# A change to a kernel

A Trainium2 kernel in raw Bass for eight cores. Each change is traced through the code before it is run; then its result is given, and at the end why.

## The inputs

From the reference program:

~~~python
kernel_name = 'mk_metaformer_d1_conv_nchw384_0df0a3'
~~~

The reference program's inputs, by name, type and shape, before any split over the cores:

~~~text
x: float32 [8, 384, 32, 32]
L0_conv_qkv_w: float32 [384, 1152]
L0_conv_qkv_b: float32 [1152]
L0_conv_proj_w: float32 [384, 384]
L0_conv_proj_b: float32 [384]
L0_conv_mlp_w1: float32 [2, 192]
L0_conv_mlp_b1: float32 [192]
L0_conv_mlp_w2: float32 [192, 8]
L0_conv_mlp_b2: float32 [8]
L0_ffn_W1: float32 [1536, 384]
L0_ffn_b1: float32 [1536]
L0_ffn_W2: float32 [384, 1536]
L0_ffn_b2: float32 [384]
~~~

## The kernel

This version passes the check below. Parts that the changes do not touch are left out, as marked.

~~~python
from contextlib import ExitStack
import concourse.bass as bass
from concourse import mybir
F32 = mybir.dt.float32
F16 = mybir.dt.float16
ALU = mybir.AluOpType
ACT = mybir.ActivationFunctionType
AX_X = mybir.AxisListType.X
P = 128
B, C, HT, WD = 8, 384, 32, 32
CORES = B
N = HT * WD
KC = C // P
HEADS = 8
D = C // HEADS
PAIRS = HEADS // 2
SEAT = P // 2
NT = N // P
RT = P // WD
HALF = N // 2
# ... lines 21 to 23 left out
FF = 4 * C
FK = FF // P
# ... lines 26 to 33 left out
PITCH = 2 * HT
PTS = 2 * HT * PITCH
ROW = (HT + NT * RT - RT - 1) * PITCH + WD
TCH = PTS // HALF
TDY = HALF // PITCH
# ... lines 39 to 43 left out
QH, QL, KH, KL = range(4)
FOLD = C // 2
BLOCK = 4
FOLD_TO = FOLD // 16
LOT = 6
LOTS = [[(0, r + n, c) for n in range(LOT)] for r in range(0, FK, LOT) for c in range(KC)]
LOTS += [[(1, r, c + n) for n in range(LOT // KC) for r in range(KC)] for c in range(0, FK, LOT // KC)]
SIGNS = (FK, FF // HALF * KC)
LOTS1 = sum(lot[0][0] == 0 for lot in LOTS)
LAST = UNITS - 1
def order(text):
    steps = []
    for word in text.split():
        kind = word.rstrip("0123456789.")
        steps.append((kind, *(int(n) for n in word[len(kind):].split(".") if n)))
# ... lines 59 to 84 left out
    norm1.1.1 norm1.1.2 rest1.1.1 fa5.0 rest1.1.2 fa6.0 fa7.0 fa8.0 fa9.0 fa10.0 fa11.0 fa0.1 fa1.1 fa2.1 fa3.1
    fa4.1 fa5.1 fa6.1 fa7.1 fa8.1 fa9.1 fa10.1 fa11.1""")
ACT_ORDER = order("""
    qk0.0 qk1.0 qk0.1 ct0 s0.1 e0.0 e0.2 qk1.1 e0.3 s0.4 e0.1 ct1 e0.5 e0.6 qk0.2 e0.4 e0.7 s1.1 e1.0 e1.2 e1.1
    qk1.2 s1.4 sums0 e1.3 e1.5 ct2 e1.4 qk0.3 e1.6 s2.1 e2.0 lift e1.7 e2.2 qk1.3 e2.3 s2.4 e2.1 ct3 e2.5 e2.4
    parts0 e2.6 e2.7 s3.1 sums1 e3.0 s3.4 e3.2 e3.1 sums2 e3.3 ct4 parts1 e3.5 e3.4 e3.7 e3.6 s4.1 e4.2 e4.0 s4.4
    sums3 e4.3 sign0.0 e4.1 sign0.1 sign0.2 sign0.3 sign0.4 sign0.5 e4.5 sign0.6 e4.4 ct5 sign0.7 e4.6 sign0.8 e4.7
    sign0.9 sign0.10 sign0.11 s5.1 e5.0 sums4 lot0 parts2 e5.2 lot1 e5.1 s5.4 lot2 e5.3 ct6 e5.5 lot3 lot4 e5.4
    parts3 e5.6 lot5 e5.7 s6.1 e6.0 e6.2 s6.4 e6.3 sums5 e6.1 sign1.0 sign1.1 e6.5 sign1.2 e6.4 sign1.3 ct7 parts4
    sign1.4 e6.6 sign1.5 sign1.6 sign1.7 sign1.8 split e6.7 s7.1 sums6 e7.2 e7.0 lot6 parts5 e7.1 s7.4 e7.3 parts6
    e7.5 e7.4 lot7 lot8 square1.0.0 e7.6 square1.0.1 square1.0.2 e7.7 lot9 sums7 lot10 lot11 var1.0 parts7 high1.0.0
    high1.0.1 high1.0.2 fa0.0 fa1.0 square1.1.0 square1.1.1 fa2.0 square1.1.2 fa3.0 fa4.0 var1.1 fa5.0 fa6.0 fa7.0
    high1.1.0 high1.1.1 high1.1.2 fa8.0 fa9.0 fa10.0 fa11.0 fa0.1 fa1.1 fa2.1 fa3.1 fa4.1 fa5.1 fa6.1 fa7.1 fa8.1
    fa9.1 fa10.1 fa11.1""")
POOL_ORDER = order("""
# ... lines 100 to 114 stand in the diff
    for step in FIRST + PE_ORDER + LATE:
        if step[0] not in WITH_TILE:
            continue
        small = step in (("ot", LAST), ("rb", LAST)) or step[0] in ("mean", "var", "rstd") and step[1:] == (1, 1)
        slot = RING + count[1] % 2 if small else count[0] % RING
        places[("qk", *step[1:]) if step[0] == "qkh" else step] = (slot, uses[slot])
        uses[slot] += 1
        count[small] += 1
    return places
PLACE = ring_places()
def metaformer(nc, x, qkv_w, qkv_b, proj_w, proj_b, mlp_w1, mlp_b1, mlp_w2, mlp_b2, W1, b1, W2, b2, live_in, out):
    x_v = x.rearrange("(k p) h w -> p k (h w)", p=P)
    out_v = out.rearrange("(k p) h w -> p k (h w)", p=P)
    tab = nc.dram_tensor("tab", (HEADS, PTS), F32, kind="Internal").ap()
    es = ExitStack()
    def sbuf(name, shape, dt=F32):
        return es.enter_context(nc.sbuf_tensor(name, shape, dt))
    def sem(name):
        return es.enter_context(nc.semaphore(name))
    with es:
        program(nc, sbuf, sem, es, x_v, out_v, tab, qkv_w, qkv_b, proj_w, proj_b, mlp_w1, mlp_b1, mlp_w2, mlp_b2,
                W1, b1, W2, b2, live_in)
def program(nc, sbuf, sem, es, x_v, out_v, tab, qkv_w, qkv_b, proj_w, proj_b, mlp_w1, mlp_b1, mlp_w2, mlp_b2,
            W1, b1, W2, b2, live_in):
    ident, mean_w = (sbuf(n, [P, P]) for n in ("ident", "mean_w"))
    idh = sbuf("idh", [P, P], F16)
    pick = sbuf("pick", [P, 2])
    eps = sbuf("eps", [P, 2])
    t = sbuf("t", [P, KC, N])
    xn = sbuf("xn", [P, 2, KC, N], F16)
    bias = sbuf("bias", [P, 2, 2, ROW])
    room = sbuf("room", [P, 7680])
    qk = sbuf("qk", [P, QBUF, 4, N], F16)
    v = sbuf("v", [P, NT, HEADS, SEAT])
    zp = sbuf("zp", [P, Z, 2, HALF])
    xo = sbuf("xo", [P, PAIRS, N])
    quot = sbuf("quot", [P, HALF])
    bv = quot[:, 0:C]
    std, rstd = (sbuf(n, [P, NT]) for n in ("std", "rstd"))
    cm = sbuf("cm", [P, 2, 2 * HT2])
    ct = sbuf("ct", [2 * HT2, 2, P], F16)
    rc, sums = (sbuf(n, [P, 2, HT2]) for n in ("rc", "sums"))
    qkb, qkb_in, qkb_cs = (sbuf(n, [P, 2 * PAIRS]) for n in ("qkb", "qkb_in", "qkb_cs"))
# ... lines 158 to 164 stand in the diff
    prod = [sbuf(f"prod{i}", [P, rows[i], GROUPS]) for i in range(2)]
    part = sbuf("part", [P, FK, FOLD_TO])
    rs, rm, live = ([sbuf(f"{n}{i}", [P, rows[i]]) for i in range(2)] for n in ("rs", "rm", "live"))
    gs, gm = ([sbuf(f"{n}{i}", [P, GROUPS]) for i in range(2)] for n in ("gs", "gm"))
    def f16(flat, cols):
        return flat.bitcast(F16).rearrange("p (k n) -> p k n", n=cols)
    QKC = 2 * HEADS * SEAT
    WC = QKC + C
    wh = f16(room[:, 0:KC * WC // 2], WC)
    wl = f16(room[:, KC * WC // 2:KC * WC], WC)
    wtmp = room[:, KC * WC:KC * (WC + 3 * C)].rearrange("p (k n) -> p k n", n=3 * C)
    raw_cols, cols = FK * C, (C, FF)
    raw = [room[:, 0:raw_cols].rearrange("p (k n) -> p k n", n=n) for n in cols]
    sg = [xn[:, :, :, :].rearrange("p s k n -> p (s k n)")[:, 0:raw_cols].rearrange("p (k n) -> p k n", n=n)
# ... lines 179 to 181 left out
    w2t = f16(room[:, PAIRS * C:PAIRS * C + FK * C // 2], C)
    made = bias[:, 1, :, :].rearrange("p h n -> p (h n)")
# ... lines 184 to 186 left out
    CH = 2 * HALF
# ... lines 188 to 191 left out
    tab_s = zp_flat[:, 4 * N:4 * N + 2 * HALF].rearrange("p (r n) -> p r n", r=2)
# ... lines 193 to 206 left out
    xs = [[zp_flat[:, KC * N + f * HALF:KC * N + (f + 1) * HALF] for f in range(2)],
          [room[:, PAIRS * C + FK * C // 2:raw_cols][:, 0:HALF]] * 2]
    fold = xn[:, :, :, :].rearrange("p s k n -> p (s k n)").bitcast(F32)[:, raw_cols // 2:raw_cols // 2 + BLOCK * FOLD]\
        .rearrange("p (k n) -> p k n", n=FOLD)
    y = bias[:, :, :, :].rearrange("p s h n -> p (s h n)")[:, 0:FK * N].rearrange("p (f k n) -> p k f n", f=2, n=HALF)
    y2 = xo
    NV = NT * HEADS * SEAT // HALF
    h = [(v_flat[:, n * HALF:(n + 1) * HALF] if n < NV else qk_flat[:, (n - NV) * HALF:(n - NV + 1) * HALF])
         .bitcast(F16).rearrange("p (s n) -> p s n", s=2) for n in range(2 * FK)]
    ring = [es.enter_context(nc.psum_tensor(f"ring{i}", [P, 2 * HALF], F32)) for i in range(RING)]
    acc = es.enter_context(nc.psum_tensor("acc", [P, 2, HALF], F32))
    tiles = [*ring, *(acc[:, f, :] for f in range(2))]
    ready = [sem(f"ready{i}") for i in range(len(tiles))]
    free = [sem(f"free{i}") for i in range(len(tiles))]
    names = ("iotas", "pads", "consts", "masks", "mlp_in", "mlp2_in", "wqkv_in", "qkb_in_s", "late_in", "flag_in",
             "coord", "hid_ready", "tab_ready", "tab_made", "tab_out", "lifted", "wh_ready", "wl_ready", "qkb_ready",
             "pool_added", "xc_ready", "sq_ready", "xs_ready", "sqs_ready", "rstd_ready", "folded", "xn_ready",
             "xh_ready", "xl_pool", "xl_dve", "qh_ready", "ones", "p_ready", "pv_done", "osb_ready", "sums_in",
             "rc_ready", "chain", "gsums", "signs", "idh_ready", "wp_pads", "wp_in", "wp_lifted", "wp_high", "wp_low",
# ... lines 226 to 232 stand in the diff
    pre_ready = [sem(f"pre_ready{i}") for i in range(2)]
    raw_in = [sem(f"raw_in{i}") for i in range(2)]
    bias_in = [sem(f"bias_in{p}") for p in range(PAIRS)]
    max_in = [sem(f"max_in{i}") for i in range(2)]
    def taken(eng, tile):
        slot, c = PLACE[tile]
        eng.wait_ge(free[slot], c + 1)
        if slot >= RING and c == 0:
            eng.wait_ge(S["osb_ready"], UNITS - 1 + slot - RING)
        return tiles[slot], ready[slot]
    def filled(eng, tile):
        slot, c = PLACE[tile]
        eng.wait_ge(ready[slot], c + 1)
        return tiles[slot], free[slot]
    def read(eng, tile):
        slot, c = PLACE[tile]
        eng.wait_ge(free[slot], c + 2)
    def backwards(a):
        return bass.AP(a.tensor, a.offset + a.shape[1] - 1, [list(a.ap[0]), [-1, a.shape[1]]])
    def half(f):
        return slice(f * HALF, (f + 1) * HALF)
    def unit(u):
        return u // 2, u % 2
    def seat(hh):
        return slice(hh * SEAT, (hh + 1) * SEAT)
    def rows_of(a, at, heads, lines):
        dims = [list(d) for d in a.ap]
        return bass.AP(a.tensor, a.offset + at, [*dims[:heads], [PITCH, lines], [1, WD]])
# ... lines 261 to 263 left out
    def score_bias(u, j):
        p, f = unit(u)
        return rows_of(bias[:, p % 2, :, :], (RT * j + (HT // 2) * (1 - f)) * PITCH, 2, HT // 2)
    def max_bias(u, hh, i):
        p, f = unit(u)
        return rows_of(bias[:, p % 2, hh, :], (HT - RT - RT * (HT2 * f + i)) * PITCH, 1, HT)
# ... lines 270 to 275 left out
    def remainder(eng, ops, ln, f, k, done):
        n = (2 * ln + f) * KC + k
        eng.wait_ge(S["xh_ready"], n + 1)
        ops.tensor_tensor(xn[:, 1, k, half(f)], xc[ln][:, k, half(f)], xn[:, 0, k, half(f)], ALU.subtract)\
            .then_inc(S[done], 1)
    FOLDS = FK // BLOCK * 5
# ... lines 282 to 295 left out
    def load_bias(eng, p, parts):
        for r in parts:
            src = bass.AP(tab.tensor, tab.offset + 2 * p * PTS + r * PITCH, [[1, WD], [PTS, 2], [1, ROW]])
            eng.dma_start(bias[r * WD:(r + 1) * WD, p % 2, :, :], src).then_inc(bias_in[p], 16)
    @block.sync
    def _(sp):
        def load_weights(i):
            if i < 2:
                if i == 1:
                    sp.wait_ge(S["signs"], FK)
                else:
                    for step in (("qk", 1, 3), ("v", NT // 2 - 1)):
                        read(sp, step)
                sp.wait_ge(max_in[1], 32 * (2 + i))
                sp.dma_start(raw[i], (W1, W2)[i].rearrange("(k p) n -> p k n", p=P)).then_inc(raw_in[i], 16)
                return
            sp.wait_ge(S["wp_pads"], 1)
            for hh in range(2):
                sp.dma_start(wp[SEAT * hh:SEAT * hh + D, :, :],
                             proj_w.rearrange("(p t d) n -> t d p n", t=2, d=D)[hh]).then_inc(S["wp_in"], 16)
        with nc.allow_non_contiguous_dma(reason="biases by partition"):
            for k in range(2):
                sp.dma_start(w1c[:, k, :], mlp_w1[k].rearrange("(a p) -> p a", a=2)).then_inc(S["mlp_in"], 16)
            sp.dma_start(b1c, mlp_b1.rearrange("(a p) -> p a", a=2)).then_inc(S["mlp_in"], 16)
            for k in range(KC):
                sp.dma_start(t[:, k, :], x_v[:, k, :]).then_inc(x_in[k], 16)
            sp.wait_ge(S["pads"], 2)
            sp.dma_start(w2p[:, :, 0:HEADS], mlp_w2.rearrange("(a p) n -> p a n", a=2)).then_inc(S["mlp2_in"], 16)
            for c in range(RT):
                sp.dma_start(b2c[c * 32:c * 32 + HEADS, :], mlp_b2.rearrange("(p a) -> p a", a=1))\
                    .then_inc(S["mlp2_in"], 16)
            sp.dma_start(wtmp, qkv_w.rearrange("(k p) n -> p k n", p=P)).then_inc(S["wqkv_in"], 16)
            sp.wait_ge(S["qkb_pads"], 1)
            for hh in range(2):
                at = qkv_b[hh * D:hh * D + 1]
                sp.dma_start(qkb_in[SEAT * hh:SEAT * hh + D, :],
                             bass.AP(at.tensor, at.offset, [[1, D], [2 * D, 2 * PAIRS]])).then_inc(S["qkb_in_s"], 16)
            sp.dma_start(bv, qkv_b[2 * C:3 * C].rearrange("(a n) -> a n", a=1).to_broadcast([P, C]))\
                .then_inc(S["bv_in"], 16)
            sp.wait_ge(S["tab_ready"], 2)
            for c in range(RT):
                sp.dma_start(tab.rearrange("h (r c n) -> c h r n", r=2, c=RT)[c], tab_s[c * 32:c * 32 + HEADS, :, :])\
                    .then_inc(S["tab_out"], 16)
            sp.wait_ge(S["tab_out"], 16 * RT)
            load_bias(sp, 0, range(RT // 2))
            load_bias(sp, 1, range(RT))
        with nc.allow_non_contiguous_dma(reason="biases by partition"):
            sp.dma_start(pb[:, :], proj_b.rearrange("(k p) -> p k", p=P)).then_inc(S["late_in"], 16)
            sp.dma_start(b1s[:, :], b1.rearrange("(k p) -> p k", p=P)).then_inc(S["late_in"], 16)
            sp.dma_start(b2s[:, :], b2.rearrange("(k p) -> p k", p=P)).then_inc(S["late_in"], 16)
            sp.dma_start(flag[:, :], live_in.to_broadcast([P, 1])).then_inc(S["flag_in"], 16)
        def next_bias(p):
            u = 2 * p - 3
            for j in range(NT):
                if (u, j) not in POOLED:
                    read(sp, ("s", u, j))
            sp.wait_ge(S["pool_added"], sum(at <= (u, NT - 1) for at in POOLED))
            load_bias(sp, p, range(RT))
        next_bias(2)
        load_weights(0)
# ... lines 356 to 366 stand in the diff
    def _(pool):
        nc.gpsimd.iota(steps_y[:, 0:PITCH], [[-1, PITCH]], base=HT - 1, channel_multiplier=0,
                       allow_small_or_imprecise_dtypes=True).then_inc(S["iotas"], 1)
        nc.gpsimd.memset(w2p, 0.0).then_inc(S["pads"], 1)
        nc.gpsimd.memset(b2c, 0.0).then_inc(S["pads"], 1)
        nc.gpsimd.memset(mean_w[:, :], 1.0 / C).then_inc(S["consts"], 1)
        nc.gpsimd.memset(eps[:, 0:1], 1e-6).then_inc(S["consts"], 1)
        nc.gpsimd.memset(eps[:, 1:2], 1e-5).then_inc(S["consts"], 1)
        nc.gpsimd.memset(qkb_in[:, :], 0.0).then_inc(S["qkb_pads"], 1)
        n = 0
        def shape(tile, base, pattern, step, fill=1.0, op=ALU.not_equal):
            nonlocal n
            if n:
                pool.wait_ge(S["masks"], n)
            nc.gpsimd.affine_select(out=tile, in_=tile, compare_op=op, fill=fill, base=base, pattern=pattern,
# ... lines 382 to 396 left out
        for s, (k, a) in enumerate(PARTS):
# ... lines 398 to 401 left out
            src, high, rest = weight_views(k, a)
            nc.gpsimd.tensor_tensor(rest, src, high, ALU.subtract).then_inc(S["wl_ready"], 1)
        pool.wait_ge(S["tab_made"], TCH)
        nc.gpsimd.memset(v[:, :, :, D:], 1.0).then_inc(S["ones"], 1)
        for i, g in enumerate((G1, G2)):
# ... lines 407 to 410 left out
        def fold_rows(i, block):
            nonlocal folds
            pool.wait_ge(raw_in[i], 16)
            at = slice(block * BLOCK, (block + 1) * BLOCK)
            src, n = raw[i].rearrange("p k (b n) -> p (k b) n", n=C)[:, at, :], FOLD
            while n >= FOLD_TO:
# ... lines 417 to 420 left out
                to = fold[:, :, 0:n] if n > FOLD_TO else part[:, at, :]
                nc.gpsimd.tensor_tensor(to, src[:, :, 0:n], src[:, :, n:2 * n], ALU.add).then_inc(S["folded"], 1)
                src, n, folds = fold, n // 2, folds + 1
        def clear_pads():
            for j in range(NT):
                if (3, j) not in POOLED:
                    read(pool, ("s", 3, j))
# ... lines 428 to 432 left out
            p, f = unit(u)
            pool.wait_ge(S["xo_high"], u + 1)
            nc.gpsimd.tensor_tensor(xo_parts[:, p, f, 1, :], quot[:, :], xo_parts[:, p, f, 0, :], ALU.subtract)\
                .then_inc(S["xo_low"], 1)
        def add_bias(u, j):
            read(pool, ("s", u, j))
            pool.wait_ge(bias_in[u // 2], 16 * RT)
            scores = lines(probs(u, j))
            nc.gpsimd.tensor_tensor(scores, scores, score_bias(u, j), ALU.add).then_inc(S["pool_added"], 1)
        def rest(ln, f, k):
            remainder(pool, nc.gpsimd, ln, f, k, "xl_pool")
        does = {"pads": clear_pads, "split": split_rest, "parts": quotients_rest, "s": add_bias, "fold": fold_rows,
                "rest": rest}
        for kind, *at in POOL_ORDER:
# ... lines 447 to 453 stand in the diff
    def _(pe):
        def table_chunk(c):
            pe.wait_ge(S["hid_ready"], c + 1)
            g = 32 * (c % RT)
            for a in range(2):
                last = nc.tensor.matmul(acc[g:g + 32, c // RT, :], w2p[:, a, :], hid[c][:, a, :], start=a == 0,
                                        stop=a == 1)
            last.then_inc(S["tab_made"], 1)
        def means(ln, f):
            buf, done = taken(pe, ("mean", ln, f))
            pe.wait_ge(S["xs_ready"], (2 * ln + f + 1) * (KC - 1))
            nc.tensor.matmul(buf[:, 0:HALF], mean_w[:, :], xs[ln][f], start=True, stop=True).then_inc(done, 1)
        def variances(ln, f):
            buf, done = taken(pe, ("var", ln, f))
            pe.wait_ge(S["sqs_ready"], (2 * ln + f + 1) * (KC - 1))
            for i in range(HT2):
                at = f * HALF + i * P
                last = nc.tensor.matmul(buf[:, i:i + 1], sq[ln][:, 0, at:at + P], mean_w[:, 0:1], start=True, stop=True)
            last.then_inc(done, 1)
        def spread_rstd(ln, f):
            buf, done = taken(pe, ("rstd", ln, f))
            pe.wait_ge(S["rstd_ready"], 2 * ln + f + 1)
            for i in range(HT2):
                c = f * HT2 + i
                last = nc.tensor.matmul(buf[:, i * P:(i + 1) * P], rstd[:, c:c + 1].to_broadcast([P, P]), ident[:, :],
                                        start=True, stop=True)
            last.then_inc(done, 1)
# ... lines 481 to 484 left out
        def project_qk(s, p, f):
            buf, done = taken(pe, ("qk", s, p)) if f == 0 else (tiles[PLACE["qk", s, p][0]], ready[PLACE["qk", s, p][0]])
            at = (s * PAIRS + p) * P
            for n, (w, x_s, k) in enumerate(terms):
# ... lines 489 to 494 left out
                last = nc.tensor.matmul(buf[:, half(f)], w[:, k, at:at + P], xn[:, x_s, k, half(f)],
                                        start=n == 0, stop=n == len(terms) - 1)
            if f == 1:
                last.then_inc(done, 1)
# ... lines 499 to 502 left out
        def project_v(n2):
            buf, done = taken(pe, ("v", n2))
# ... lines 505 to 508 left out
            for e in range(2):
                at = (2 * n2 + e) * P
                for n, (w, s, k) in enumerate(terms):
                    last = nc.tensor.matmul(buf[:, e * HALF:e * HALF + C], xn[:, s, k, at:at + P], w[:, k, QKC:WC],
                                            start=n == 0, stop=n == len(terms) - 1)
            last.then_inc(done, 1)
        def max_scores(u, n):
# ... lines 516 to 519 left out
            buf, done = taken(pe, ("m", u, n))
            at = N - (f * HT2 + i + 1) * P
            for e in range(2):
                last = nc.tensor.matmul(buf[:, half(e)], qk[seat(hh), p, QH, at:at + P], qk[seat(hh), p, KH, half(e)],
                                        start=True, stop=True)
            last.then_inc(done, 1)
        def turn_maxima(u):
            buf, done = taken(pe, ("ct", u))
            read(pe, ("m", u, NT - 1))
            nc.tensor.transpose(buf[0:2 * HT2, 0:P], cm[:, u % 2, :], ident[:, :]).then_inc(done, 1)
        def scores(u, j):
            p, f = unit(u)
            buf, done = taken(pe, ("s", u, j))
            if j == 0:
                for side in range(2):
                    read(pe, ("qk", side, p))
                pe.wait_ge(max_in[u % 2], 32 * (u // 2 + 1))
            for n, (keys, queries) in enumerate(((KH, QH), (KH, QL), (KL, QH))):
                for hh in range(2):
                    last = nc.tensor.matmul(buf[:, half(hh)], qk[seat(hh), p, keys, j * P:(j + 1) * P],
                                            qk[seat(hh), p, queries, half(1 - f)], start=n == 0, stop=n == 2)
            last.then_inc(done, 1)
        def values(u, j):
# ... lines 543 to 545 left out
            if first:
                if u == 0:
                    pe.wait_ge(S["ones"], 1)
                    pe.wait_ge(S["tab_ready"], 2)
                    read(pe, ("v", NT // 2 - 1))
                if u >= 2:
                    pe.wait_ge(S["osb_ready"], u - 1)
            for hh in range(2):
                last = nc.tensor.matmul(acc[SEAT * hh:SEAT * (hh + 1), f, :], v[:, j, 2 * p + hh, :],
                                        zp[:, (u * NT + j) % Z, hh, :], start=first, stop=last_one)
            last.then_inc(S["pv_done"], 1)
        def turn_sums(u):
            p, f = unit(u)
            buf, done = taken(pe, ("ot", u))
            pe.wait_ge(S["osb_ready"], u + 1)
            for i in range(HT2):
                last = nc.tensor.matmul(buf[:, 2 * i:2 * i + 2], xo[:, p, f * HALF + i:(f + 1) * HALF:HT2], pick[:, :],
                                        start=True, stop=True)
            last.then_inc(done, 1)
        def spread_sums(u):
            buf, done = taken(pe, ("rb", u))
            read(pe, ("ot", u)) if u == LAST else pe.wait_ge(S["rc_ready"], u + 1)
            for i in range(HT2):
                for hh in range(2):
                    last = nc.tensor.matmul(buf[SEAT * hh:SEAT * (hh + 1), i:HALF:HT2],
                                            rc[:, hh, i:i + 1].to_broadcast([P, SEAT]), ident[:, :],
                                            start=True, stop=True)
            last.then_inc(done, 1)
        def group_sums(i):
            buf, done = taken(pe, ("gsum", i))
            pe.wait_ge(S["gsums"], i + 1)
            nc.tensor.matmul(buf[:, 0:GROUPS], mean_w[:, :], gs[i][:, :], start=True, stop=True).then_inc(done, 1)
        def turn_lot(q):
            buf, done = taken(pe, ("lot", q))
# ... lines 580 to 584 left out
            for n, (_, r, c) in enumerate(LOTS[q]):
                last = nc.tensor.transpose(dst[:, n * P:(n + 1) * P], sg[i][:, r, c * P:(c + 1) * P], idh[:, :])
            last.then_inc(done, 1)
        def project_out(step, m, f, pairs):
            buf, done = taken(pe, (step, m, f))
# ... lines 590 to 592 left out
            for p in pairs:
                for n, (w, part) in enumerate(((wph, 0), (wpl, 0), (wph, 1))):
                    last = nc.tensor.matmul(buf[:, 0:HALF], w[:, p, m * P:(m + 1) * P], xo_parts[:, p, f, part, :],
                                            start=p == pairs[0] and n == 0, stop=p == pairs[-1] and n == 2)
            last.then_inc(done, 1)
# ... lines 598 to 601 left out
        def first_layer(o, f):
            buf, done = taken(pe, ("fa", o, f))
            if o == f == 0:
                read(pe, ("lot", LOTS1 - 1))
            for s in range(2):
                for k in range(KC):
                    if o == s == 0:
                        pe.wait_ge(S["xh_ready"], (2 + f) * KC + k + 1)
                    elif o == k == 0:
                        normalised(1, f)
                    last = nc.tensor.matmul(buf[:, 0:HALF], w1t[:, k, o * P:(o + 1) * P], xn[:, s, k, half(f)],
                                            start=s == 0 and k == 0, stop=s == 1 and k == KC - 1)
            last.then_inc(done, 1)
        def spread_max(s):
            buf, done = taken(pe, ("gam", s))
# ... lines 617 to 630 stand in the diff
        def keep_clock(n):
            for _ in range(n):
                nc.tensor.matmul(acc[:, 0, 0:P], mean_w[:, :], mean_w[:, :], start=True, stop=True)
        pe.wait_ge(S["consts"], 3)
        pe.wait_ge(S["mlp2_in"], 16 * (RT + 1))
        for c in range(TCH):
            table_chunk(c)
        for f in range(2):
            means(0, f)
        for f in range(2):
            variances(0, f)
        pe.wait_ge(S["masks"], 4)
        for f in range(2):
            spread_rstd(0, f)
        does = {"qkh": project_first, "qk": project_second, "v": project_v, "m": max_scores, "ct": turn_maxima, "s": scores, "pv": values,
                "ot": turn_sums, "rb": spread_sums, "gsum": group_sums, "lot": turn_lot, "pa": project_most,
                "pb": project_last, "fa": first_layer, "mean": means, "var": variances, "rstd": spread_rstd}
        for kind, *at in PE_ORDER:
            does[kind](*at)
# ... lines 650 to 658 stand in the diff
        def square(ln, f, k):
            if k < KC - 1:
                act.wait_ge(S["xc_ready"], (2 * ln + f) * (KC - 1) + k + 1)
            else:
                read(act, ("mean", ln, f))
            nc.scalar.activation(sq[ln][:, k, half(f)], xc[ln][:, k, half(f)], ACT.Square).then_inc(S["sq_ready"], 1)
        def deviation(ln, f):
            buf, done = filled(act, ("var", ln, f))
            nc.scalar.activation(std[:, f * HT2:(f + 1) * HT2], buf[:, 0:HT2], ACT.Sqrt, bias=eps[:, ln:ln + 1])\
                .then_inc(done, 1)
        def high_part(ln, f, k):
            if ln == 1 and k == 0:
                filled(act, ("lot", len(LOTS) - 1))
            if k < KC - 1:
                act.wait_ge(S["xn_ready"], (2 * ln + f) * (KC - 1) + k + 1)
            else:
                read(act, ("rstd", ln, f))
            nc.scalar.activation(xn[:, 0, k, half(f)], xc[ln][:, k, half(f)], ACT.Copy).then_inc(S["xh_ready"], 1)
        def qk_high(s, p):
            buf, _ = filled(act, ("qk", s, p))
# ... lines 679 to 681 left out
            nc.scalar.activation(qk[:, p, KH if s else QH, :], buf[:, :] if s else backwards(buf[:, :]),
                                 ACT.Identity, bias=qkb[:, c:c + 1]).then_inc(S["qh_ready"], 1)
        def maxima_out(u):
            buf, done = filled(act, ("ct", u))
# ... lines 686 to 689 left out
            read(act, ("ct", u))
            for hh in range(2):
                act.dma_start(qk[SEAT * hh + D:SEAT * hh + D + 1, p, QH, half(1 - f)],
                              ct[hh * HT2:(hh + 1) * HT2, u % 2, :]).then_inc(max_in[u % 2], 16)
        def scores_out(u, j):
            buf, done = filled(act, ("s", u, j))
            probs_free(act, u, j)
            nc.scalar.activation(probs(u, j), buf[:, :].rearrange("p (h n) -> p h n", h=2), ACT.Copy).then_inc(done, 1)
        def exponentials(u, j):
            if (u, j) in POOLED:
                act.wait_ge(S["pool_added"], POOLED.index((u, j)) + 1)
            else:
                read(act, ("s", u, j))
            nc.scalar.activation(probs(u, j), probs(u, j), ACT.Exp, scale=SCALE).then_inc(S["p_ready"], 1)
        def products_out(u):
            p, f = unit(u)
            act.wait_ge(S["pv_done"], (u + 1) * NT)
            nc.scalar.activation(backwards(xo[:, p, half(f)]), acc[:, f, :], ACT.Copy).then_inc(S["osb_ready"], 1)
            if u < LAST:
# ... lines 709 to 711 left out
                for hh in range(2):
                    row = xo[SEAT * hh + D:SEAT * hh + D + 1, p, half(f)]
                    act.dma_start(sums[:, hh, :], row.rearrange("o (t i) -> o t i", i=HT2)).then_inc(S["sums_in"], 16)
        def quotients_high(u):
            p, f = unit(u)
            read(act, ("rb", u))
            nc.scalar.activation(xo_parts[:, p, f, 0, :], quot[:, :], ACT.Copy).then_inc(S["xo_high"], 1)
        def lift_image():
            act.wait_ge(S["late_in"], 48)
            for m in range(KC):
                nc.scalar.activation(t[:, m, :], t[:, m, :], ACT.Identity, bias=pb[:, m:m + 1])\
# ... lines 723 to 727 left out
        def take_signs(i, n):
            act.wait_ge(S["chain"], 5 * (i + 1))
            if i == 1 and n == 0:
                filled(act, ("lot", LOTS1 - 1))
            r, part = divmod(n, SIGNS[i] // rows[i])
            at = slice(None) if i == 0 else half(part)
            nc.scalar.activation(sg[i][:, r, at], raw[i][:, r, at], ACT.Sign, bias=rm[i][:, r:r + 1],
                                 scale=live[i][:, r:r + 1]).then_inc(S["signs"], 1)
        def lot_out(q):
            buf, done = filled(act, ("lot", q))
            i, r, c = LOTS[q][0]
            dst = w1t[:, c, r * P:(r + LOT) * P] if i == 0 else \
                w2t[:, c:c + LOT // KC, :].rearrange("p c n -> p (c n)")
            nc.scalar.activation(dst, buf[:, :].bitcast(F16)[:, 0:LOT * P], ACT.Copy).then_inc(done, 1)
        def first_out(o, f):
            buf, done = filled(act, ("fa", o, f))
            if o == 0:
                for j in range(NT):
                    if (5 + 2 * f, j) not in POOLED:
                        read(act, ("s", 5 + 2 * f, j))
# ... lines 748 to 759 stand in the diff
            for k, a in parts:
                src, high, _ = weight_views(k, a)
                nc.scalar.activation(high, src, ACT.Copy, scale=WS).then_inc(S["wh_ready"], 1)
        for c in range(TCH):
            act.wait_ge(pre_ready[c % 2], c // 2 + 1)
            nc.scalar.activation(hid[c], pre[c].rearrange("p a y x -> p a (y x)"), ACT.Gelu).then_inc(S["hid_ready"], 1)
        for f in range(2):
            for k in range(KC):
                square(0, f, k)
        act.wait_ge(S["tab_out"], 16 * RT)
        load_bias(act, 0, range(RT // 2, RT))
        act.wait_ge(S["wqkv_in"], 16)
        high_weights(PARTS[0:KC])
        for f in range(2):
            deviation(0, f)
        for f in range(2):
            for k in range(KC):
                high_part(0, f, k)
        high_weights(PARTS[KC:])
        act.wait_ge(S["masks"], 2)
        nc.scalar.activation(idh[:, :], ident[:, :], ACT.Copy).then_inc(S["idh_ready"], 1)
        does = {"qk": qk_high, "ct": maxima_out, "s": scores_out, "e": exponentials, "sums": products_out,
                "sign": take_signs, "lot": lot_out, "fa": first_out, "square": square, "var": deviation,
                "high": high_part, "parts": quotients_high, "lift": lift_image, "split": split_weights}
        for kind, *at in ACT_ORDER:
            does[kind](*at)
        act.wait_ge(S["s_ready0"], 1)
        for f in range(2):
# ... lines 788 to 800 stand in the diff
            for k in range(KC):
                dve.wait_ge(x_in[k], 16) if ln == 0 else read(dve, ("pb", k, f))
                if k > 0:
                    n = (2 * ln + f) * (KC - 1) + k
                    if k > 1:
                        dve.wait_ge(S["xs_ready"], n - 1)
                    nc.vector.tensor_tensor(xs[ln][f], t[:, 0, half(f)] if k == 1 else xs[ln][f], t[:, k, half(f)],
                                            ALU.add).then_inc(S["xs_ready"], 1)
        def centred(ln, f, k):
            buf, done = filled(dve, ("mean", ln, f))
            nc.vector.tensor_tensor(xc[ln][:, k, half(f)], t[:, k, half(f)], buf[:, 0:HALF], ALU.subtract)\
                .then_inc(S["xc_ready"] if k < KC - 1 else done, 1)
        def square_sum(ln, f):
            for k in range(1, KC):
                n = (2 * ln + f) * (KC - 1) + k
# ... lines 816 to 818 left out
                nc.vector.tensor_tensor(sq[ln][:, 0, half(f)], sq[ln][:, 0, half(f)], sq[ln][:, k, half(f)], ALU.add)\
                    .then_inc(S["sqs_ready"], 1)
        def inverse(ln, f):
            read(dve, ("var", ln, f))
            at = slice(f * HT2, (f + 1) * HT2)
            nc.vector.reciprocal(rstd[:, at], std[:, at]).then_inc(S["rstd_ready"], 1)
        def normalise(ln, f, k):
            buf, done = filled(dve, ("rstd", ln, f))
            nc.vector.tensor_tensor(xc[ln][:, k, half(f)], xc[ln][:, k, half(f)], buf[:, 0:HALF], ALU.mult)\
# ... lines 828 to 830 left out
        def qk_rest(s, p):
            buf, done = filled(dve, ("qk", s, p))
# ... lines 833 to 838 left out
        def v_out(n2):
            buf, done = filled(dve, ("v", n2))
            if n2 == 0:
                dve.wait_ge(S["bv_in"], 16)
            for e in range(2):
                last = nc.vector.scalar_tensor_tensor(out=v[:, 2 * n2 + e, :, 0:D],
                                                      in0=buf[:, e * HALF:e * HALF + C].rearrange("p (h d) -> p h d", d=D),
                                                      scalar=1.0 / WS, in1=bv.rearrange("p (h d) -> p h d", d=D),
                                                      op0=ALU.mult, op1=ALU.add)
            last.then_inc(done, 1)
        def row_max(u, n):
# ... lines 850 to 853 left out
            buf, done = filled(dve, ("m", u, n))
# ... lines 855 to 858 left out
        def add_bias(u, j):
            buf, done = filled(dve, ("s", u, j))
# ... lines 861 to 863 left out
        def divide(u):
            p, f = unit(u)
            buf, done = filled(dve, ("rb", u))
            if u:
                dve.wait_ge(S["xo_low"], u)
            nc.vector.tensor_tensor(quot[:, :], xo[:, p, half(f)], buf[:, 0:HALF], ALU.mult).then_inc(done, 1)
        def inverse_sums(u):
# ... lines 871 to 874 left out
            buf, done = filled(dve, ("ot", u))
# ... lines 876 to 893 left out
        def group_means(i):
            g, shape = (G1, G2)[i], [P, rows[i], GROUPS]
            buf, done = filled(dve, ("gsum", i))
            nc.vector.tensor_scalar(gm[i][:, :], buf[:, 0:GROUPS], -float(C) / (g * cols[i]), None, ALU.mult)\
                .then_inc(done, 1)
            read(dve, ("gsum", i))
# ... lines 900 to 902 left out
        def residual(step, m, f):
            buf, done = filled(dve, (step, m, f))
            if step == "pa" and m == 0:
                dve.wait_ge(S["t_ready"], KC)
            if step == "pb":
                read(dve, ("pa", m, f))
            nc.vector.scalar_tensor_tensor(out=t[:, m, half(f)], in0=buf[:, 0:HALF], scalar=1.0 / WS,
                                           in1=t[:, m, half(f)], op0=ALU.mult, op1=ALU.add).then_inc(done, 1)
        def residual_most(m, f):
            residual("pa", m, f)
        def residual_last(m, f):
            residual("pb", m, f)
        def largest(src, s, n):
            nc.vector.tensor_reduce(out=am[:, s, n:n + 1], in_=src, axis=AX_X, op=ALU.max, apply_absolute_value=True)\
                .then_inc(S[f"max{s}"], 1)
        def scale_of(s, n):
            dve.wait_ge(S[f"max{s}"], n)
            nc.vector.tensor_reduce(out=am1[:, s:s + 1], in_=am[:, s, 0:n], axis=AX_X, op=ALU.max)\
                .then_inc(S[f"am{s}"], 1)
            buf, done = filled(dve, ("gam", s))
            nc.vector.tensor_reduce(out=gam[:, s:s + 1], in_=buf[:, 0:P], axis=AX_X, op=ALU.max).then_inc(done, 1)
            read(dve, ("gam", s))
            nc.vector.tensor_scalar(ge[:, s:s + 1], gam[:, s:s + 1], QEPS, 1.0 / QB, ALU.add, ALU.mult)\
                .then_inc(S[f"link{s}"], 1)
# ... lines 927 to 932 stand in the diff
            n = f * FK + k
            dve.wait_ge(S["g_ready"], n + 1)
            nc.vector.tensor_scalar(h[n][:, 0, :], y[:, k, f, :], CLIP, None, ALU.min).then_inc(S["hh_ready"], 1)
            dve.wait_ge(S["hh_ready"], n + 1)
            nc.vector.scalar_tensor_tensor(out=h[n][:, 1, :], in0=y[:, k, f, :], scalar=CLIP,
                                           in1=h[n][:, 0, :], op0=ALU.min, op1=ALU.subtract)\
                .then_inc(S["hl_ready"], 1)
        for w in (wh, wl):
            nc.vector.memset(w[:, :, 0:QKC].rearrange("p k (b d) -> p k b d", d=SEAT)[:, :, :, D:], 0.0)\
                .then_inc(S["coord"], 1)
        dve.wait_ge(S["iotas"], 1)
        nc.vector.tensor_scalar(steps_y[:, PITCH:], steps_y[:, 0:PITCH], 1.0 / (HT - 1), None, ALU.mult)\
            .then_inc(S["coord"], 1)
        dve.wait_ge(S["coord"], 3)
# ... lines 947 to 952 left out
        def lift(columns, parts):
            dve.wait_ge(S["wh_ready"], parts)
# ... lines 955 to 971 left out
        lift(slice(0, 2 * C), KC)
# ... lines 973 to 977 left out
        dve.wait_ge(S["qkb_ready"], 1)
        nc.vector.tensor_tensor(qkb[:, :], qkb_in[:, :], qkb_cs[:, :], ALU.add).then_inc(S["qkb_ready"], 1)
        for f in range(2):
            for k in range(KC):
                normalise(0, f, k)
            for k in range(1, KC):
                rest(0, f, k)
        lift(slice(2 * C, 3 * C), 2 * KC)
        def lift_weights():
            dve.wait_ge(S["wp_in"], 32)
            nc.vector.tensor_scalar(wp, wp, WS, None, ALU.mult).then_inc(S["wp_lifted"], 1)
        does = {"split": lift_weights, "qk": qk_rest, "v": v_out, "m": row_max, "s": add_bias, "ot": inverse_sums,
                "rb": divide, "gsum": group_means, "pa": residual_most, "pb": residual_last, "centre": centred,
                "norm": normalise, "rest": rest, "xs": channel_sum, "sq": square_sum, "rsum": row_sums,
# ... lines 992 to 1009 stand in the diff
            m, f = OUTS[n]
            tile = y2[:, m, half(f)]
            if step == "above":
                nc.vector.tensor_scalar(tile, tile, sc[:, 1:2], hi[:, 0:1], ALU.mult, ALU.min).then_inc(S["clipped"], 1)
            elif step == "below":
                dve.wait_ge(S["clipped"], OWN_OUTS.index(n) + 1)
                nc.vector.scalar_tensor_tensor(out=t[:, m, half(f)], in0=tile, scalar=lo[:, 0:1], in1=t[:, m, half(f)],
                                               op0=ALU.max, op1=ALU.add).then_inc(S["out_ready"], 1)
            else:
                dve.wait_ge(S["scaled"], SHARED_OUTS.index(n) + 1)
                nc.vector.tensor_scalar(tile, tile, hi[:, 0:1], lo[:, 0:1], ALU.min, ALU.max)\
                    .then_inc(S["shared_clipped"], 1)
_SHAPES = {"x": (C, HT, WD), "L0_conv_qkv_w": (C, 3 * C), "L0_conv_qkv_b": (3 * C,), "L0_conv_proj_w": (C, C),
           "L0_conv_proj_b": (C,), "L0_conv_mlp_w1": (2, MLP), "L0_conv_mlp_b1": (MLP,),
# ... lines 1024 to 1040 left out
~~~

## The check

Each version is built for the chip and then run in the instruction-level simulator with its race detector on. The run must end, and the outputs must be finite and agree with the reference within bounds. A version can fail by a data race, a semaphore race, a deadlock, NaN or inf, wrong values, a read of memory that it has not written, or a refusal by the build. The simulator fills memory that was never written with NaN and refuses most reads of bytes that still belong to an earlier tile. The race detector takes semaphore waits and drains, with what follows from them, as order. Queue order serves between TensorE's matmuls and transposes, except in the row-tile case below; on another engine it does not order a compute instruction's write after an earlier compute instruction's read, whatever the distance. It also counts as data races, when nothing orders them, two engines on one PSUM bank and 32-partition quadrant, reads included; two matmuls from different row tiles of one tiling mode into one bank and quadrant; and two Pool instructions in which different Q7 cores both read or both write the same 16 partitions, the cores being counted from each operand's start partition. A wait on an engine's compute instruction covers its earlier compute instructions. Most reads of SBUF or PSUM bytes last written under another tensor's name are refused, padding included.

## Change 1, to the kernel above

~~~diff
--- before.py
+++ after.py
@@ -100,15 +100,20 @@
     s0.1 s0.4 s1.1 s1.4 s2.1 s2.4 s3.1 parts0 s3.4 fold0.0 fold0.1 fold0.2 s4.1 s4.4 parts1 s5.1 parts2 pads s5.4
     fold1.0 fold1.1 fold1.2 s6.1 parts3 s6.4 parts4 split s7.1 parts5 parts6 s7.4 parts7 rest1.0.0 rest1.1.0""")
 FIRST = [("mean", 0, 0), ("mean", 0, 1), ("var", 0, 0), ("var", 0, 1), ("rstd", 0, 0), ("rstd", 0, 1)]
-LATE = [("gam", 0)] + [("fb", m, f) for f in range(2) for m in range(KC)] + [("gam", 1)]
+LATE = [("gam", 0)] + [("fb", m) for m in range(KC)] + [("gam", 1)]
 POOLED = [tuple(at) for kind, *at in POOL_ORDER if kind == "s"]
 E_AT = {tuple(at): n for n, at in enumerate(at for kind, *at in ACT_ORDER if kind == "e")}
 PV_AT = {tuple(at): n for n, at in enumerate(at for kind, *at in PE_ORDER if kind == "pv")}
 OUTS = [(m, f) for f in range(2) for m in range(KC)]
 SHARED_OUTS = (2, 4)
 OWN_OUTS = (0, 1, 3, 5)
-FINISH = (("above", 0), ("above", 1), ("below", 0), ("both", 2), ("below", 1), ("above", 3), ("both", 4), ("below", 3),
-          ("above", 5), ("below", 5))
+FINISH = (("above", 0), ("above", 1), ("both", 2), ("above", 3), ("both", 4), ("above", 5), ("below", 0), ("below", 1),
+          ("below", 3), ("below", 5))
+PIECES = [(m, f, slice(f * HALF, (f + 1) * HALF)) for m, f in OUTS[:-1]]
+PIECES += [(KC - 1, 1, slice(HALF + n * HALF // 2, HALF + (n + 1) * HALF // 2)) for n in range(2)]
+def bank_of(n):
+    at = PIECES[n][2]
+    return at if n < len(PIECES) - 1 else slice(at.start - HALF, at.stop - HALF)
 WITH_TILE = ("qkh", "v", "m", "ct", "s", "rb", "gsum", "lot", "pa", "pb", "mean", "var", "rstd", "ot", "fa", "fb", "gam")
 def ring_places():
     places, uses, count = {}, [0] * (RING + 2), [0, 0]
@@ -158,7 +163,7 @@
     pb = sbuf("pb", [P, KC])
     b1s, b2s = sbuf("b1s", [P, FK]), sbuf("b2s", [P, KC])
     flag, hi, lo = (sbuf(n, [P, 1]) for n in ("flag", "hi", "lo"))
-    am = sbuf("am", [P, 2, 2 * FK])
+    am = sbuf("am", [P, 2, 2 * FK + 1])
     am1, gam, ge, sc = (sbuf(n, [P, 2]) for n in ("am1", "gam", "ge", "sc"))
     rows = (FK, KC)
     mask = [sbuf(f"mask{i}", [P, rows[i], GROUPS]) for i in range(2)]
@@ -226,7 +231,7 @@
              "t_ready", "xo_high", "xo_low", "qkb_pads", "bv_in",
              "max0", "max1", "am0", "am1", "link0", "link1",
              "s_ready0", "s_ready1", "bound", "g_ready", "hh_ready", "hl_ready", "clipped", "out_ready", "scaled",
-             "shared_clipped", "shared_out",
+             "shared_clipped", "shared_out", "y_part", "fb_done", "y2_ready",
              "out_done")
     S = {n: sem("s_" + n) for n in names}
     x_in = [sem(f"x_in{k}") for k in range(KC)]
@@ -356,11 +361,9 @@
         next_bias(3)
         load_weights(1)
         load_weights(2)
-        for n, (m, f) in enumerate(OUTS):
-            if n in SHARED_OUTS:
-                sp.wait_ge(S["shared_out"], SHARED_OUTS.index(n) + 1)
-            else:
-                sp.wait_ge(S["out_ready"], OWN_OUTS.index(n) + 1)
+        for i, n in enumerate(OWN_OUTS):
+            m, f = OUTS[n]
+            sp.wait_ge(S["out_ready"], i + 1)
             sp.dma_start(out_v[:, m, half(f)], t[:, m, half(f)]).then_inc(S["out_done"], 16)
         sp.wait_ge(S["out_done"], 16 * 2 * KC)
     @block.gpsimd
@@ -447,7 +450,7 @@
             does[kind](*at)
         for i, n in enumerate(SHARED_OUTS):
             m, f = OUTS[n]
-            pool.wait_ge(S["shared_clipped"], i + 1)
+            pool.wait_ge(S["shared_clipped"], len(SHARED_OUTS))
             nc.gpsimd.tensor_tensor(t[:, m, half(f)], t[:, m, half(f)], y2[:, m, half(f)], ALU.add)\
                 .then_inc(S["shared_out"], 1)
     @block.tensor
@@ -617,14 +620,23 @@
             pe.wait_ge(S[f"am{s}"], 1)
             nc.tensor.matmul(buf[:, 0:P], am1[:, s:s + 1].to_broadcast([P, P]), ident[:, :], start=True, stop=True)\
                 .then_inc(done, 1)
-        def second_layer(f, ms):
-            bufs = [taken(pe, ("fb", m, f)) for m in ms]
+        def second_layer(pieces):
+            bufs = []
+            for n in pieces:
+                m, f, at = PIECES[n]
+                if f == 0:
+                    buf, done = taken(pe, ("fb", m))
+                else:
+                    buf, done = tiles[PLACE["fb", m][0]], S["fb_done"]
+                if n == len(PIECES) - 1:
+                    read(pe, ("fb", m))
+                bufs.append((m, f, at, buf[:, bank_of(n)], done))
             for k in range(FK):
-                n = f * FK + k
                 for s in range(2):
-                    pe.wait_ge(S[("hh_ready", "hl_ready")[s]], n + 1)
-                    for m, (buf, done) in zip(ms, bufs):
-                        last = nc.tensor.matmul(buf[:, 0:HALF], w2t[:, k, m * P:(m + 1) * P], h[n][:, s, :],
+                    pe.wait_ge(S[("hh_ready", "hl_ready")[s]], bufs[0][1] * FK + k + 1)
+                    for m, f, at, buf, done in bufs:
+                        src = h[f * FK + k][:, s, at.start - f * HALF:at.stop - f * HALF]
+                        last = nc.tensor.matmul(buf, w2t[:, k, m * P:(m + 1) * P], src,
                                                 start=k == 0 and s == 0, stop=k == FK - 1 and s == 1)
                         if k == FK - 1 and s == 1:
                             last.then_inc(done, 1)
@@ -650,9 +662,10 @@
         keep_clock(KEEP)
         spread_max(0)
         keep_clock(KEEP)
-        second_layer(0, range(KC))
-        second_layer(1, range(KC - 1))
-        second_layer(1, range(KC - 1, KC))
+        second_layer(range(KC))
+        second_layer(range(KC, 2 * KC - 1))
+        for n in range(2 * KC - 1, len(PIECES)):
+            second_layer([n])
         spread_max(1)
     @block.scalar
     def _(act):
@@ -748,12 +761,19 @@
                 act.wait_ge(S["pool_added"], sum(at <= (5 + 2 * f, NT - 1) for at in POOLED))
             if o == f == 0:
                 act.wait_ge(S["late_in"], 48)
-            nc.scalar.activation(y[:, o, f, :], buf[:, 0:HALF], ACT.Identity, bias=b1s[:, o:o + 1])\
-                .then_inc(done, 1)
-        def second_out(m, f):
-            buf, done = filled(act, ("fb", m, f))
-            nc.scalar.activation(y2[:, m, half(f)], buf[:, 0:HALF], ACT.Identity, bias=b2s[:, m:m + 1])\
-                .then_inc(done, 1)
+            parts = 2 if (o, f) == (FK - 1, 1) else 1
+            for n in range(parts):
+                at = slice(n * HALF // parts, (n + 1) * HALF // parts)
+                nc.scalar.activation(y[:, o, f, at], buf[:, at], ACT.Identity, bias=b1s[:, o:o + 1])\
+                    .then_inc(done if n == parts - 1 else S["y_part"], 1)
+        def second_out(n):
+            m, f, at = PIECES[n]
+            if f == 0:
+                buf, done = filled(act, ("fb", m))
+            else:
+                buf, done = tiles[PLACE["fb", m][0]], S["y2_ready"]
+                act.wait_ge(S["fb_done"], n - KC + 1)
+            nc.scalar.activation(y2[:, m, at], buf[:, bank_of(n)], ACT.Identity, bias=b2s[:, m:m + 1]).then_inc(done, 1)
         for s in free:
             act.sem_inc(s, 1)
         def high_weights(parts):
@@ -788,13 +808,16 @@
             for k in range(FK):
                 nc.scalar.activation(y[:, k, f, :], y[:, k, f, :], ACT.Gelu, scale=sc[:, 0:1])\
                     .then_inc(S["g_ready"], 1)
-        for f in range(2):
-            for m in range(KC):
-                second_out(m, f)
+        for n in range(len(PIECES)):
+            second_out(n)
         act.wait_ge(S["s_ready1"], 1)
         for n in SHARED_OUTS:
             m, f = OUTS[n]
             nc.scalar.activation(y2[:, m, half(f)], y2[:, m, half(f)], ACT.Copy, scale=sc[:, 1:2]).then_inc(S["scaled"], 1)
+        for i, n in enumerate(SHARED_OUTS):
+            m, f = OUTS[n]
+            act.wait_ge(S["shared_out"], i + 1)
+            act.dma_start(out_v[:, m, half(f)], t[:, m, half(f)]).then_inc(S["out_done"], 16)
     @block.vector
     def _(dve):
         def channel_sum(ln, f):
@@ -927,6 +950,12 @@
             dve.wait_ge(S[f"link{s}"], 1)
             nc.vector.reciprocal(sc[:, s:s + 1], ge[:, s:s + 1]).then_inc(S[f"s_ready{s}"], 1)
         def first_max(o, f):
+            if (o, f) == (FK - 1, 1):
+                dve.wait_ge(S["y_part"], 1)
+                largest(y[:, o, f, 0:HALF // 2], 0, f * FK + o)
+                read(dve, ("fa", o, f))
+                largest(y[:, o, f, HALF // 2:], 0, f * FK + o + 1)
+                return
             read(dve, ("fa", o, f))
             largest(y[:, o, f, :], 0, f * FK + o)
         def hidden(k, f):
@@ -992,18 +1021,20 @@
                 "rstd": inverse, "fa": first_max}
         for kind, *at in DVE_ORDER:
             does[kind](*at)
-        scale_of(0, 2 * FK)
+        scale_of(0, 2 * FK + 1)
         dve.wait_ge(S["flag_in"], 16)
         nc.vector.tensor_scalar(hi[:, :], flag[:, :], CLIP, None, ALU.mult).then_inc(S["bound"], 1)
         nc.vector.tensor_scalar(lo[:, :], flag[:, :], -CLIP, None, ALU.mult).then_inc(S["bound"], 1)
         for f in range(2):
             for k in range(FK):
                 hidden(k, f)
-        for f in range(2):
-            for m in range(KC):
-                read(dve, ("fb", m, f))
-                largest(y2[:, m, half(f)], 1, f * KC + m)
-        scale_of(1, 2 * KC)
+        for n, (m, f, at) in enumerate(PIECES):
+            if f == 0:
+                read(dve, ("fb", m))
+            else:
+                dve.wait_ge(S["y2_ready"], n - KC + 1)
+            largest(y2[:, m, at], 1, n)
+        scale_of(1, len(PIECES))
         dve.wait_ge(S["s_ready1"], 1)
         dve.wait_ge(S["bound"], 2)
         for step, n in FINISH:
~~~

### Trace

1. Hunks in order.
 - Tables: `LATE` goes from six `fb` entries to three. `FINISH` is reordered. `PIECES` and `bank_of` are new.
 - `am` grows from 2·24 to 2·25 floats per partition.
 - Semaphores `y_part`, `fb_done` and `y2_ready` are added.
 - SP stores only `OWN_OUTS`. Pool waits for both `shared_clipped` increments.
 - `second_layer` takes pieces and uses both banks of a ring tile. The PE call list changes with it.
 - `first_out` splits the last tile in two, and `second_out` goes by piece.
 - ACT issues the two shared stores.
 - `first_max` splits the last maximum, `scale_of` counts become 25 and 7, and the DVE piece loop changes.

2. PIECES. `OUTS[:-1]` gives n=0..2 as (0..2, f=0, 0:512) and n=3,4 as (0,1, f=1, 512:1024). The two extra entries are n=5 (2,1,512:768) and n=6 (2,1,768:1024), so there are seven. `bank_of` returns the slice itself for n=0..5 and 256:512 for n=6. A ring tile is [P, 1024] F32, which is two 2 KiB banks. Pieces 0..2 are therefore in bank 0 of their tiles, 3..5 in bank 1, and 6 in the upper half of bank 0 of the m=2 tile. Each output stays inside one bank.

3. Slots. PSUM has 8 banks and `acc` takes two, so at most three two-bank ring tiles fit; with RING=3 and `gam0` in slot s, fb0 is s+1, fb1 is s+2, fb2 is s, gam1 is s+1. Places are counted once per `("fb", m)`. Does each use make exactly one `ready` and one `free` increment? For f=0, `taken` returns `ready[slot]` and the stop matmul increments it; `second_out` gets `free[slot]` from `filled`. For f=1 the code substitutes `S["fb_done"]` and `S["y2_ready"]`. The ring counts thus stay at one per place, and gam1's `free[slot] >= c + 1` is met by ACT's piece 0.

4. Is bank 1 free when piece 3 starts? `taken(pe, ("fb", 0))` waits for the previous tile of that slot to be released as a whole, and nothing else takes the slot before gam1. While PE writes bank 1 of fb0, ACT may still read piece 0 in bank 0. The Trainium skill's PSUM page makes a collision a matter of one bank and quadrant, so these two accesses do not meet.

5. Piece 6 is the dangerous one: it writes bank 0 of the fb2 tile, which ACT reads for piece 2. The line `if n == len(PIECES) - 1: read(pe, ("fb", m))` has m=2 and waits for `free >= c + 2`, the increment on ACT's activation of piece 2. After it, ACT can be reading piece 5 in bank 1, the other bank. `start=True` at k=0, s=0 clears the bits of bank 0 only, and no open accumulation is there. DVE reads `y2` in SBUF, not this bank.

6. gam1 writes columns 0:128 of bank 0 in fb0's tile. It waits for `am1`, which comes after `max1 >= 7`, hence after all of ACT's `second_out` reads. Its `ready` count is c+1 with no stray increment from f=1. No conflict remains there.

7. `fb_done`: PE increments it for pieces 3, 4, 5, 6, giving 1..4. `second_layer(range(3, 5))` ends with k=11, s=1 for piece 3 and then piece 4, and matmuls complete in program order according to the TensorE page. ACT waits for n−2: 1, 2, 3, 4. `y2_ready` has the same numbers for DVE. Each has a single incrementing engine.

8. Operands: piece 5 uses `h[12+k][:, s, 0:256]` and piece 6 uses `256:512`. Output widths are 256 in both cases. The h waits use `bufs[0][1] * FK + k + 1`: 1..12 for f=0 and 13..24 for f=1, matching `hidden`'s n+1. In the piece loops f is the same for the whole group, so the shadowed `f` is harmless.

9. Last first-layer tile: for (11,1), ACT writes y columns 0:256 and increments `y_part`, then 256:512 and increments `done`. DVE waits for `y_part >= 1` and reads 0:256 into am column 23, then `read(dve, ("fa", 11, 1))` and column 24. ACT's second write is to other bytes than DVE's first read. The total of `max0` is 23+2=25 and the last column is 24 of 25, so `scale_of(0, 25)` reads only written columns. The slot is released only by the second activation, after both PSUM reads. The in-place Gelu waits for `s_ready0`, after both maxima.

10. `am` row 1: columns 0..6 are written and `scale_of(1, 7)` reads 0:7. `max1` reaches 7. Growth is eight bytes per partition; the total depends on sizes not printed.

11. FINISH: the `clipped` increments come in the order 0, 1, 3, 5, which are 1..4, and `below` waits for `OWN_OUTS.index(n) + 1`, so each covers its own `above`. Tile (2,1) is written as pieces 5 and 6, and DVE waited for `y2_ready` 4 earlier. `both` 2 and 4 wait for `scaled` 1 and 2, which ACT does after `s_ready1`; ACT does not need anything from FINISH before that. There is no cycle.

12. Shared outputs: Pool waits for 2, then adds (2,0) and (1,1) into t. ACT waits for `shared_out` 1 and 2 and then stores. DVE's `below` touches the other four halves of t. SP waits for `out_ready` 1..4, incremented in OWN_OUTS order. Is SP's final count still right? Four SP stores and two ACT stores give 96 = `16 * 2 * KC`. Only this full sum is waited for, so mixed increments cannot pass it early. ACT's wait on Pool comes after its last `scaled`, which Pool needs through DVE, so no deadlock arises.

13. Ranking: no fault has been found. The riskiest access is piece 6's reuse of bank 0 in fb2's tile, closed by `read(pe, ("fb", m))`; next is the halved maximum, closed by `y_part` and the 25-column `am`. The numerical results should be unchanged, as maxima over pieces give the same maximum. The forecast is that the version passes.

Verdict before the run: it passes the check (chance of passing: 93 in 100).

### Result

The version passed the check. It also gave the right result on a Trainium2 chip.

## Why change 1 passed

A near version failed with a data race:

~~~text
PsumBankConflict: PSUM bank conflict (core 0): Activation READ(ring1) and the earlier PE WRITE(ring1) both use PSUM bank 3, partitions 0-31, and nothing orders them: the earlier instruction is PE instruction #1451 and engine Activation is only synchronized with PE instructions through #1431.
Prior Instruction I-2294 :  PE Matmult wait:S[s_hl_ready]>=22 out=[dt.float32@ring1_set+768:[[1024, 128], [1, 256]]] in=[dt.float16@qk_set+14080:[[16384, 128], [1, 256]], dt.float16@room_set+6784:[[15360, 128], [1, 128]]] start_tensor_calc=False stop_tensor_calc=False tile_size=(128, 128) tile_position=(0, 0) 
[cut]
~~~

From that version to this one (the hunks that bear on the fault; one other is left out):

~~~diff
--- before.py
+++ after.py
@@ -112,4 +112,7 @@
 PIECES = [(m, f, slice(f * HALF, (f + 1) * HALF)) for m, f in OUTS[:-1]]
 PIECES += [(KC - 1, 1, slice(HALF + n * HALF // 2, HALF + (n + 1) * HALF // 2)) for n in range(2)]
+def bank_of(n):
+    at = PIECES[n][2]
+    return at if n < len(PIECES) - 1 else slice(at.start - HALF, at.stop - HALF)
 WITH_TILE = ("qkh", "v", "m", "ct", "s", "rb", "gsum", "lot", "pa", "pb", "mean", "var", "rstd", "ot", "fa", "fb", "gam")
 def ring_places():
@@ -620,16 +623,19 @@
         def second_layer(pieces):
             bufs = []
-            for m, f, at in pieces:
+            for n in pieces:
+                m, f, at = PIECES[n]
                 if f == 0:
                     buf, done = taken(pe, ("fb", m))
                 else:
                     buf, done = tiles[PLACE["fb", m][0]], S["fb_done"]
-                bufs.append((m, f, at, buf, done))
+                if n == len(PIECES) - 1:
+                    read(pe, ("fb", m))
+                bufs.append((m, f, at, buf[:, bank_of(n)], done))
             for k in range(FK):
                 for s in range(2):
-                    pe.wait_ge(S[("hh_ready", "hl_ready")[s]], pieces[0][1] * FK + k + 1)
+                    pe.wait_ge(S[("hh_ready", "hl_ready")[s]], bufs[0][1] * FK + k + 1)
                     for m, f, at, buf, done in bufs:
                         src = h[f * FK + k][:, s, at.start - f * HALF:at.stop - f * HALF]
-                        last = nc.tensor.matmul(buf[:, at], w2t[:, k, m * P:(m + 1) * P], src,
+                        last = nc.tensor.matmul(buf, w2t[:, k, m * P:(m + 1) * P], src,
                                                 start=k == 0 and s == 0, stop=k == FK - 1 and s == 1)
                         if k == FK - 1 and s == 1:
@@ -768,5 +774,5 @@
                 buf, done = tiles[PLACE["fb", m][0]], S["y2_ready"]
                 act.wait_ge(S["fb_done"], n - KC + 1)
-            nc.scalar.activation(y2[:, m, at], buf[:, at], ACT.Identity, bias=b2s[:, m:m + 1]).then_inc(done, 1)
+            nc.scalar.activation(y2[:, m, at], buf[:, bank_of(n)], ACT.Identity, bias=b2s[:, m:m + 1]).then_inc(done, 1)
         for s in free:
             act.sem_inc(s, 1)
~~~

The likeliest break was the last half-piece. Output (2,1) is computed in two parts, and ACT reads piece 5 while PE computes piece 6.

In the near version both used `buf[:, at]`, so piece 5 lay at columns 512:768 and piece 6 at 768:1024 of the same tile, in one 2 KiB bank. The message shows that write: `ring1_set+768`, width 256, PSUM bank 3, with `s_hl_ready>=22`, which is f=1, k=9, s=1. Matmul 1451 is the 20th after 1431, and k=9, s=1 is the 20th of piece 6, so 1431 is piece 5's last matmul. The reading instruction is cut off, but it must be ACT's read of piece 5: that read waits only for `fb_done` 3, which piece 5's last matmul gives, while ACT's read of piece 6 waits for 4.

Here `bank_of(6)` gives 256:512, in the tile's other bank, for both writer and reader. That bank held piece 2, and `read(pe, ("fb", m))` waits until ACT has copied it out.

The deciding rule is stated by the message and the check: two engines on one bank and 32-partition quadrant need an order, even at disjoint columns. The Trainium skill's page on PSUM says the same of the chip.

The trace in hindsight. Step 5 decided it, with step 2's bank map: piece 6 shares no bank with piece 5, and piece 2's read is waited for. Step 3 took RING=3 from the bank count, since its value is left out; the message, with fb2's tile named `ring1` in bank 3, agrees with two banks per ring tile. Step 10 left the space total open because sizes are not printed; the build settles that it fits. The pass also settles, for the simulator, the mixed `out_done` count of step 12 and the split maximum of step 9; the chip run gave the right result.

To carry over. When a PSUM output is split so that one engine evacuates a part while TensorE computes the next, check that the two parts lie in different banks or different 32-partition quadrants, and that a wait covers the last read of whatever the new bank and quadrant held before.
